# A change to a kernel

A Trainium2 kernel in raw Bass. Each change is traced through the code before it is run; then its result is given, and at the end why.

## The inputs

From the reference program:

~~~python
kernel_name = 'mk_sandwich_d1_jaxref_r8_631e5f'
~~~

The reference program's inputs, by name, type and shape:

~~~text
L0_attn_x: float32 [4, 512, 256]
L0_attn_Wq1: float32 [256, 128]
L0_attn_Wq2: float32 [128, 512]
L0_attn_Wk1: float32 [256, 128]
L0_attn_Wk2: float32 [128, 512]
L0_attn_Wv: float32 [256, 512]
L0_attn_Wo: float32 [512, 256]
L0_attn_norm_w: float32 [512]
L0_ffn_W1: float32 [6, 1024, 256]
L0_ffn_B1: float32 [6, 1024]
L0_ffn_W2: float32 [6, 256, 1024]
L0_ffn_B2: float32 [6, 256]
L0_ffn_LN_G: float32 [5, 256]
L0_ffn_LN_B: float32 [5, 256]
~~~

## The kernel

This version passes the check below. Parts that the changes do not touch are left out, as marked.

~~~python
import numpy as np
import concourse.bass as bass
from concourse import mybir
from contextlib import ExitStack
NT = 4
NB = 6
SPIN = 15
TAIL = 2
TOK = 512
TAIL = 2
LAG = 3
RING = 4
EARLY = 2
XR = 4
HR = 4
SR = 2
EPS_LN = 1e-5
EPS_RMS = 1e-6
A_AT = [0.0, 20.4, 55.5, 91.9]
A_LONG = [22.0, 31.5, 43.7, 43.1]
F_AT = 50.01
W_AT = 10.46
F_MIX = 5.97
F_STEP = 2.62
LASTS = {"sync": 0.45, "scalar": 0.62, "vector": 0.68, "gpsimd": 1.3, "tensor": 1.52,
         "_st": 0.41, "_mv": 0.16, "_nm": 0.6, "_rs": 1.05, "_ve": 0.22, "_ng": 0.22, "_nb": 0.22, "ms": 0.16,
         "turn": 0.6, "turned": 0.6, "zk": 0.84, "zq": 0.84, "rms": 0.6, "proj": 1.6, "ua": 1.07, "u": 0.62,
         "t1": 0.6, "t2": 0.72, "a": 0.73, "scan": 1.28, "olo": 0.8, "o": 0.68, "ssum": 1.36,
         "f_rs": 0.75, "f_nm": 0.41, "x1": 0.8, "ghi": 0.7, "gf": 0.66,
         "wp_hi": 1.06, "wv_hi": 1.06, "wo_hi": 1.06, "wq1_hi": 0.42, "wk1_hi": 0.42,
         "wp_lo": 1.45, "wq2_lo": 1.45, "wk2_lo": 1.45, "wv_lo": 2.4, "wo_lo": 2.4, "wq1_lo": 0.42, "wk1_lo": 0.8,
         "wo_scaled": 1.9, "wo_sum": 1.15, "wo_mean": 0.16, "bias": 0.23, "nw": 0.22,
         "sum1": 1.45, "sum2": 1.45, "mu": 0.27, "va": 0.27, "vae": 0.16, "rsd": 2.92, "nn": 0.74, "y": 0.74,
         "ft": 0.38, "inj": 1.9, "end": 1.6, "fin0": 0.41, "fin1": 0.75,
         "mhalf": 0.1, "quarter": 0.1, "half": 0.1, "one": 0.06, "warm": 2.9, "idle_in": 0.53, "spin": 5.7}
FREE = {"sync": 0.0, "scalar": 0.11, "vector": 0.09, "gpsimd": 0.05, "tensor": 0.16}
HOP = 0.07
LAND = 2.1
RATE = 2.4e5
def arrange(queues, ring_free, slot_free, moved):
    todo = {e: sorted(q, key=lambda o: (o[0], o[1])) for e, q in queues.items()}
    order = {e: [] for e in queues}
    clock = {e: 0.0 for e in queues}
    ends, issued = {}, set()
    banks, bank_of, prior = [None] * (RING + EARLY), {}, {}
    shut = set()
    slots, slot_of = [None] * XR, {}
    wire = 0.0
    def kept(who):
        if who[0] != "mm1":
            return shut
        last = who[1] == 4 * NB - 1
        return shut | set(range(RING - 2 if last else RING, RING + EARLY))
    def lasts(e, done):
        if done is None:
            return LASTS[e] if e != "gpsimd" else 0.69
        return LASTS.get(done[0], LASTS.get(done[0][-3:], LASTS[e]))
    def free(places, freed_by, but=()):
        found = None
        for i, who in enumerate(places):
            if i in but:
                continue
            if who is None:
                at = 0.0
            elif freed_by[who] in ends:
                at = ends[freed_by[who]] + HOP
            else:
                continue
# ... lines 69 to 71 left out
    def start(e, o):
        t = clock[e]
        for w in o[2]:
            if w[0] == "after":
                if w[1] not in issued:
                    return None
            elif w[0] == "ring":
                f = free(banks, ring_free, kept(w[1]))
                if f is None:
                    return None
                t = max(t, f[0])
                if w[1][0] == "turn" and w[1][1:3] not in slot_of:
                    f = free(slots, slot_free)
                    if f is None:
                        return None
# ... lines 87 to 89 left out
            elif w[0] == "give":
                f = free(slots, slot_free)
                if f is None:
                    return None
                t = max(t, f[0])
            elif w[0] == "claim":
                f = free(banks[w[1]:w[1] + 1], ring_free)
                if f is None:
                    return None
                t = max(t, f[0])
            elif w in ends:
                t = max(t, ends[w] + HOP)
# ... lines 102 to 104 left out
    while any(todo.values()):
# ... lines 106 to 141 left out
        if done:
            issued.add(done)
            ends[done] = t + spent
            if done in moved:
                wire = max(wire, t + spent) + moved[done] / RATE
                ends[done] = wire + LAND
        todo[e].remove(o)
        order[e].append(o)
    return order, bank_of, slot_of, prior
def f_key(g):
    return F_AT + F_MIX * min(g, 16) + F_STEP * max(g - 16, 0)
def sandwich(nc, x, wq1, wk1, wq2, wk2, wv, wo, nw, w1, b1, w2, b2, lng, lnb, ident_in, out):
    f32 = mybir.dt.float32
    f32r = mybir.dt.float32r
    ALU = mybir.AluOpType
    ACT = mybir.ActivationFunctionType
    ctx = ExitStack()
    with ctx:
        def sb(name, shape, dt=f32):
            return ctx.enter_context(nc.sbuf_tensor(name, shape, dt))
        X = sb("X", [128, NT, 4, 256])
        R = sb("R", [128, NT, 4, 256])
        XH = sb("XH", [128, XR, 2, TOK], f32r)
        XL = sb("XL", [128, XR, 2, TOK], f32r)
        WH = sb("WH", [128, 2, 4096], f32r)
        WL = sb("WL", [128, 2, 4096], f32r)
        STG = sb("STG", [128, SR, 1024])
        HH = sb("HH", [128, HR, TOK], f32r)
        HL = sb("HL", [128, HR, TOK], f32r)
        BS = sb("BS", [128, NB * 2])
        LG = sb("LG", [128, NB * 2 - 2])
        LB = sb("LB", [128, NB * 2 - 2])
        SA = sb("SA", [128, TOK])
        TB = sb("TB", [128, TOK])
        MB = sb("MB", [128, 2, TOK])
# ... lines 177 to 180 left out
        MU = sb("MU", [128, 16])
        VS = sb("VS", [128, 16])
        VN = sb("VN", [128, 16])
        RN = sb("RN", [128, 16])
        FB = sb("FB", [128, TOK])
        AB = sb("AB", [128, 2, TOK])
        KB = sb("KB", [128, 2, TOK])
        QB = sb("QB", [128, 4, TOK])
        SB = sb("SB", [128, 4, TOK])
        UH = sb("UH", [128, 2, TOK], f32r)
        UL = sb("UL", [128, 2, TOK], f32r)
        OH = sb("OH", [128, 2, TOK], f32r)
        OL = sb("OL", [128, 2, TOK], f32r)
        B1 = sb("B1", [128, NB * 8])
        NW = sb("NW", [128, 4])
        ID = sb("ID", [128, 128])
        ONE = sb("ONE", [128, 1])
        WARM = sb("WARM", [128, 1])
        QU = sb("QU", [128, 1])
        MH = sb("MH", [128, 16])
        ST = sb("ST", [128, NT, 4, 6])
        MV = sb("MV", [128, NT, 4, 2])
        VE = sb("VE", [128, NT, 4])
        RS = sb("RS", [128, NT, 4])
        MS = sb("MS", [128, NT, 4])
        NM = sb("NM", [128, NT, 4])
        NBS = sb("NBS", [128, NT, 4])
        HALF = sb("HALF", [128, 1])
        BK = [ctx.enter_context(nc.psum_tensor(f"BK{i}", [128, TOK], f32)) for i in range(8)]
        PA = [BK[6], BK[7]]
        ACC = [[BK[4], BK[5]], [BK[6], BK[7]]]
        SUMS = nc.dram_tensor("sums", (4 * NB, 2, 128, 16), f32, kind="Internal").ap()
        queues = {e: [] for e in ("sync", "scalar", "vector", "gpsimd", "tensor")}
        sems, place = {}, {}
        ring_free, slot_free = {}, {}
        bank_of, slot_of, moved = {}, {}, {}
        def op(engine, key, waits, emit, done=None, step=1):
            queues[engine].append((key, len(queues[engine]), waits, emit, done, step))
        def product(key, waits, emit, done, freed):
            ring_free[done] = freed
            op("tensor", key, [*waits, ("ring", done)], lambda e: emit(e, bank_of[done]), done)
        def load(key, dst, src, name, waits=(), engine="sync"):
            moved[name] = 4 * int(np.prod(dst.shape))
            op(engine, key, waits, lambda e: e.dma_start(dst, src), name, 16)
        AW = {"q1": 0, "k1": 256, "q2": 512, "k2": 1024, "v": 1536, "o": 2560}
        raw = {"q1": R[:, 3, 0, :], "k1": R[:, 3, 1, :],
# ... lines 227 to 232 left out
        for c in range(4):
            load(-100 + c, X[:, 0, c, :], x[0][:, c, :], (f"ldx0{c}",),
                 engine="sync" if c % 2 == 0 else "scalar")
        for w, key in (("q1", -97), ("k1", -96), ("q2", -93), ("k2", -92), ("v", -91)):
            load(key, raw[w], srcs[w], ("ldw_" + w,))
        load(-95, ID[:, :], ident_in, ("ldid",))
        for t in range(1, NT):
            load(-80 + t, X[:, t, :, :], x[t], (f"ldx{t}",))
        load(-85, NW[:, :], nw, ("ldnw",))
        load(-84, raw["o"], srcs["o"], ("ldw_o",))
        load(-70, B1[:, :], b1, ("ldb1",))
        load(-69, BS[:, :], b2, ("ldb2",))
        load(-68, LG[:, :], lng, ("ldlg",))
        load(-67, LB[:, :], lnb, ("ldlb",))
        op("vector", -100, [], lambda e: e.memset(ONE[:, :], 1.0), ("one",))
        op("gpsimd", -100, [], lambda e: e.memset(MH[:, :], -0.5), ("mhalf",))
# ... lines 249 to 252 left out
        def spin(e):
            for i in range(SPIN):
                r = e.matmul(PA[1][:, :], OH[:, 0, 0:128], OH[:, 0, :], start=True, stop=True)
            return r
        op("tensor", -100, [("idle_in",)], spin, ("spin",))
        op("scalar", -96.5, [("one",)], lambda e: e.activation(WARM[:, :], ONE[:, :], ACT.Gelu), ("warm",))
        def split(key, src, hi, lo, name, ready, hi_waits=(), lo_waits=(), lo_engine="gpsimd"):
            op("scalar", key, [*ready, *hi_waits],
               lambda e: e.activation(hi, src, ACT.Copy), (name + "_hi",))
            op(lo_engine, key + 0.5, [(name + "_hi",), *ready, *lo_waits],
               lambda e: e.tensor_tensor(lo, src, hi.bitcast(f32), ALU.subtract), (name + "_lo",))
        for w, key in (("q1", -60), ("k1", -59), ("q2", -12.6), ("k2", -12.4), ("v", -12.2)):
            a, early = AW[w], w in ("q1", "k1")
            split(key, raw[w], WH[:, 1, a:a + size[w]], WL[:, 1, a:a + size[w]], "w" + w, [("ldw_" + w,)],
                  hi_waits=[("after", ("xhi", "l1", 0, 1))] if w == "v" else [],
                  lo_waits=[("f_nm", c) for c in range(4)], lo_engine="vector" if early else "gpsimd")
        op("gpsimd", -2, [("ldw_o",), ("nw",)],
# ... lines 270 to 274 left out
        def piece(p):
            b, i = (p - 1) // 4, (p - 1) % 4
            src = (w1 if i < 2 else w2)[b][:, (i % 2) * 1024:(i % 2) * 1024 + 1024]
            return b, i, src, 1024 * i
        for p in range(1, 1 + 4 * NB):
# ... lines 280 to 307 left out
        op("gpsimd", 5.0, [("ldb2",), ("ldlb",)],
           lambda e: e.tensor_tensor(BS[:, 2:], BS[:, 2:], LB[:, :], ALU.add), ("bias",))
        def feat(t, k):
            return R[:, t, :, k * 128:(k + 1) * 128]
        def by_chunk(ap):
            return ap.rearrange("p (c m) -> p c m", c=4)
        def stats(key, name, t, src, ready, gap=0.0):
            for c in range(4):
                op("vector", key + gap * c, [w for w in ready(c)],
# ... lines 317 to 333 left out
            op("gpsimd", key + gap * 4 + 0.7, [(name + "_rs", t), (name + "_ng", t)],
               lambda e: e.tensor_tensor(NBS[:, t, :], NM[:, t, :], RS[:, t, :], ALU.mult), (name + "_nb", t))
        def norm(key, name, t, dst, src, gap=0.0, extra=()):
            for c in range(4):
                op("scalar", key + gap * c, [(name + "_nb", t), (name + "_rs", t), *extra],
                   lambda e, c=c: e.activation(dst[:, c, :], src(c), ACT.Identity, bias=NBS[:, t, c:c + 1],
                                               scale=RS[:, t, c:c + 1]),
                   (name + "_nm", t, c))
        def first_norm(K, src, ready):
            for c in range(4):
                op("vector", K + 0.4 * c, ready(c), lambda e, c=c: e.bn_stats(ST[:, 0, c, :], src(c)), ("f_st", c))
# ... lines 345 to 358 left out
            for k in range(2):
                def tr(e, bank, cs, k=k):
                    for c in cs:
                        m = e.transpose(bank[:, c * 128:(c + 1) * 128], R[:, 0, c, k * 128:(k + 1) * 128], ID[:, :])
                    return m
# ... lines 364 to 371 left out
                op("vector", K + 7 + 0.1 * k, [("xhi", "l1", 0, k), ("slot", "l1", 0)],
                   lambda e, k=k, ev=ev: e.tensor_tensor(XL[:, slot_of["l1", 0], k, :], bank_of[ev][:, :],
                                                         XH[:, slot_of["l1", 0], k, :].bitcast(f32), ALU.subtract),
                   ("xlo", "l1", 0, k))
        def turn(key, name, t, ready, last_use, gap=1.2):
            slot_free[name, t] = last_use
            for k in range(2):
                def tr(e, bank, k=k):
                    for c in range(4):
                        m = e.transpose(bank[:, c * 128:(c + 1) * 128], R[:, t, c, k * 128:(k + 1) * 128], ID[:, :])
                    return m
                ev = ("turn", name, t, k)
                product(key + gap * k, [*ready, ("ldid",)], tr, ev, ("xlo", name, t, k))
                op("scalar", key + gap * k + 0.8, [ev, ("slot", name, t)],
                   lambda e, k=k, ev=ev: e.activation(XH[:, slot_of[name, t], k, :], bank_of[ev][:, :], ACT.Copy),
                   ("xhi", name, t, k))
                if name == "l3":
                    op("scalar", key + gap * k + 1.3, [ev, ("after", ("xhi", name, t, k))],
                       lambda e, k=k, ev=ev: e.activation(feat(t, k), by_chunk(bank_of[ev][:, :]), ACT.Copy),
                       ("xn", t, k))
                op("vector", key + gap * k + 1.5,
                   [("xhi", name, t, k), ("slot", name, t)] + ([("xn", t, k)] if name == "l3" else []),
                   lambda e, k=k, ev=ev: e.tensor_tensor(XL[:, slot_of[name, t], k, :], bank_of[ev][:, :],
                                                         XH[:, slot_of[name, t], k, :].bitcast(f32), ALU.subtract),
                   ("xlo", name, t, k))
        def xt(name, t, k):
            return XH[:, slot_of[name, t], k, :], XL[:, slot_of[name, t], k, :]
        def mm3(e, dst, pairs, first=True, last=True, fresh=None):
            todo = []
            for (sh, sl), (mh, ml) in pairs:
                todo += [(sl, mh), (sh, ml), (sh, mh)]
            for i, (s, m) in enumerate(todo):
                r = e.matmul(dst, s, m, start=first and i == 0, stop=last and i == len(todo) - 1)
            return r
        def w_att(name, a, n):
            a += AW[name]
            return WH[:, 1, a:a + n], WL[:, 1, a:a + n]
        for t in range(NT):
            A, LONG = A_AT[t], A_LONG[t]
            def x_of(c, t=t):
                return X[:, t, c, :]
            def p_of(c):
                return PA[c // 2][:, (c % 2) * 256:(c % 2) * 256 + 256]
# ... lines 415 to 426 left out
                def up_hi(e, bank, w=w, t=t):
                    for k in range(2):
                        (wh, wl), (xh, xl) = w_att(w, 128 * k, 128), xt("l1", t, k)
                        e.matmul(bank[:, :], wl, xh, start=(k == 0), stop=False)
                        r = e.matmul(bank[:, :], wh, xh, start=False, stop=False)
                    return r
                def up_lo(e, w=w, t=t, half=half):
                    for k in range(2):
                        (wh, wl), (xh, xl) = w_att(w, 128 * k, 128), xt("l1", t, k)
                        r = e.matmul(bank_of[half][:, :], wh, xl, start=False, stop=(k == 1))
                    return r
# ... lines 438 to 456 left out
            for m in range(4):
                M = A + 2.0 + (LONG - 2) / 4 * m
                i = 4 * t + m
                p = i % 2
                def before(name, d=2, i=i):
                    return [(name, (i - d) // 4, (i - d) % 4)] if i >= d else []
                zk, v = ("zk", t, m), ("v", t, m)
                product(M, [("ulo", t, 1), ("wk2_lo",)],
                        lambda e, bank, m=m: mm3(e, bank[:, :], [(w_att("k2", 128 * m, 128), (UH[:, 1, :], UL[:, 1, :]))]),
                        zk, ("t1", t, m))
                product(M + 1.0, [("xlo", "l1", t, 1), ("wv_lo",), ("after", zk)],
                        lambda e, bank, m=m, t=t: mm3(e, bank[:, :], [(w_att("v", 512 * k + 128 * m, 128), xt("l1", t, k))
                                                                      for k in range(2)]),
                        v, ("o", t, m))
                ab, kb, qb, hb = AB[:, p, :], KB[:, p, :], QB[:, m, :], SB[:, m, :]
                op("scalar", M + 1.0, [zk, *before("t2", 1)],
                   lambda e, zk=zk: e.activation(FB[:, :], bank_of[zk][:, :], ACT.Tanh, scale=0.5), ("t1", t, m))
                op("scalar", M + 1.7, [("t1", t, m), ("quarter",), *before("kv"), *before("a")],
                   lambda e, kb=kb: e.activation(kb, FB[:, :], ACT.Tanh, scale=0.25, bias=QU[:, :]), ("t2", t, m))
                op("scalar", M + 2.4, [("t2", t, m), ("half",), *before("scan")],
                   lambda e, ab=ab, kb=kb: e.activation(ab, kb, ACT.Identity, scale=0.5, bias=HALF[:, :]), ("a", t, m))
                op("vector", M + 3.3, [v, ("t2", t, m)],
# ... lines 479 to 483 left out
                op("vector", M + 6.0, [("scan", t, m), ("q", t, m)],
                   lambda e, qb=qb, v=v: e.tensor_tensor(qb, qb, bank_of[v][:, :], ALU.mult), ("o", t, m))
                op("scalar", M + 7.4, [("o", t, m), *before("proj")],
                   lambda e, qb=qb, p=p: e.activation(OH[:, p, :], qb, ACT.Copy), ("ohi", t, m))
                op("scalar", M + 8.0, [("o", t, m)] + ([("rms", t - 1)] if t else []),
                   lambda e, qb=qb, hb=hb: e.activation(hb, qb, ACT.Square), ("osq", t, m))
                op("vector", M + 8.1, [("o", t, m), ("ohi", t, m), *before("proj")],
                   lambda e, qb=qb, p=p: e.tensor_tensor(OL[:, p, :], qb, OH[:, p, :].bitcast(f32), ALU.subtract),
                   ("olo", t, m))
                def proj(e, p=p, m=m):
                    wh, wl = w_att("o", 256 * m, 256)
                    for c in range(4):
                        oh, ol = (h[:, p, c * 128:(c + 1) * 128] for h in (OH, OL))
                        dst = PA[c // 2][:, (c % 2) * 256:(c % 2) * 256 + 256]
                        for i, (s, w) in enumerate(((ol, wh), (oh, wl), (oh, wh))):
                            r = e.matmul(dst, s, w, start=(m == 0 and c % 2 == 0 and i == 0),
                                         stop=(m == 3 and i == 2), skip_group_check=True)
                    return r
                op("tensor", M + 8.8, [("olo", t, m), ("ohi", t, m), ("wo_lo",)]
                   + ([("after", ("proj", t, m - 1))] if m else [("l2_nm", t - 1, c) for c in range(4)] if t else []), proj, ("proj", t, m))
            for m in range(1, 4):
                op("gpsimd", A + 2.0 + (LONG - 2) / 4 * m + 8.6,
                   [("osq", t, m), ("osq", t, 0) if m == 1 else ("ssum", t, m - 1)],
                   lambda e, m=m: e.tensor_tensor(SB[:, 0, :], SB[:, 0, :], SB[:, m, :], ALU.add), ("ssum", t, m))
            def rms(e, bank):
                for c in range(4):
                    r = e.matmul(bank[:, c:c + 1], SB[:, 0, c * 128:(c + 1) * 128], ONE[:, :],
                                 start=(c == 0), stop=True, skip_group_check=True)
                return r
            Z = M + 9.5
# ... lines 514 to 518 left out
            norm(Z + 4.5, "l2", t, R[:, t], p_of, 0.3, [("turned", k) if t == 0 else ("turn", "l1", t, k) for k in range(2)])
            for c in range(4):
                op("gpsimd", Z + 5.5 + 0.6 * c, [("l2_nm", t, c)],
                   lambda e, t=t, c=c: e.tensor_tensor(X[:, t, c, :], X[:, t, c, :], R[:, t, c, :], ALU.add),
                   ("x1", t, c))
            stats(Z + 7, "l3", t, x_of, lambda c, t=t: [("x1", t, c)], 0.4)
            norm(Z + 11.5, "l3", t, R[:, t], x_of, 0.3, [("x1", t, c) for c in range(4)])
            turn(Z + 13, "l3", t, [("l3_nm", t, c) for c in range(4)], ("mm1", t, 7))
        def gather(key, n, s, part, whole, ready, free):
            put, got = (f"put{s + 1}", n), (f"got{s + 1}", n)
            load(key, SUMS[n, s], part, put, [ready])
            src = SUMS[n, s].rearrange("(g q) b -> q g b", g=4)
            for h in range(4):
                load(key + 2.5 + 0.1 * h, whole[32 * h:32 * h + 32], src, got if h == 3 else (f"{got[0]}{'abc'[h]}", n),
                     [put, *free])
        def layer_norm(E, n, b, t):
            p, name = n % 2, f"f{b}"
            def before(*names):
                return [(x[:-1], n - 1, 1) if x in ("nn1", "ctr1") else (x, n - 1) for x in names if n]
            op("gpsimd", E + 1.5, [("y", n, 0), ("y", n, 1), *before("tr2")],
               lambda e: e.tensor_tensor(by_chunk(SA[:, :]), feat(t, 0), feat(t, 1), ALU.add), ("sum1", n))
            op("vector", E + 3.2, [("sum1", n), *before("red2")], lambda e: e.transpose(TB[:, :], SA[:, :]), ("tr1", n))
            op("vector", E + 3.9, [("tr1", n)],
               lambda e: e.tensor_reduce(P1[:, p, :], TB[:, :].rearrange("p (b f) -> p b f", f=32),
                                         mybir.AxisListType.X, ALU.add), ("red1", n))
            gather(E + 4.8, n, 0, P1[:, p, :], G1[:, p], ("red1", n), before("tot1"))
            op("vector", E + 9.8, [("got1", n), *before("mub")],
               lambda e: e.tensor_reduce(MU[:, :], G1[:, p].rearrange("p g b -> p b g"), mybir.AxisListType.X, ALU.add),
               ("tot1", n))
            op("vector", E + 10.2, [("tot1", n), *before("ctr1")],
               lambda e: e.transpose(MB[:, 0, :].rearrange("p (b f) -> p b f", f=32),
                                     MU[:, :].unsqueeze(2).to_broadcast([128, 16, 32])), ("mub", n))
            for k in range(2):
                op("vector", E + 11 + 0.7 * k, [("mub", n)],
                   lambda e, k=k: e.scalar_tensor_tensor(feat(t, k), by_chunk(MB[:, 0, :]), -1.0 / 256, feat(t, k),
                                                         ALU.mult, ALU.add), ("ctr", n, k))
                op("scalar", E + 12 + 0.7 * k, [("ctr", n, k), ("red1", n) if k else ("tr1", n)],
                   lambda e, k=k: e.activation(by_chunk((SA, TB)[k][:, :]), feat(t, k), ACT.Square), ("sqr", n, k))
            op("gpsimd", E + 13.5, [("sqr", n, 0), ("sqr", n, 1)],
               lambda e: e.tensor_tensor(SA[:, :], SA[:, :], TB[:, :], ALU.add), ("sum2", n))
            op("vector", E + 15.2, [("sum2", n)], lambda e: e.transpose(TB[:, :], SA[:, :]), ("tr2", n))
            op("vector", E + 15.9, [("tr2", n)],
               lambda e: e.tensor_reduce(P2[:, p, :], TB[:, :].rearrange("p (b f) -> p b f", f=32),
                                         mybir.AxisListType.X, ALU.add), ("red2", n))
            gather(E + 16.8, n, 1, P2[:, p, :], G2[:, p], ("red2", n), before("tot2"))
            op("vector", E + 21.8, [("got2", n), *before("vae")],
               lambda e: e.tensor_reduce(VS[:, :], G2[:, p].rearrange("p g b -> p b g"), mybir.AxisListType.X, ALU.add),
               ("tot2", n))
            op("vector", E + 22.1, [("tot2", n)] + before("rsd"),
               lambda e: e.tensor_scalar(VN[:, :], VS[:, :], 1.0 / 256, EPS_LN, ALU.mult, ALU.add), ("vae", n))
            op("gpsimd", E + 22.5, [("vae", n), ("mhalf",)] + before("rsb"),
               lambda e: e.tensor_tensor(RN[:, :], VN[:, :], MH[:, :], ALU.pow), ("rsd", n))
            op("vector", E + 25.5, [("rsd", n), *before("nn1")],
               lambda e: e.transpose(MB[:, 1, :].rearrange("p (b f) -> p b f", f=32),
                                     RN[:, :].unsqueeze(2).to_broadcast([128, 16, 32])), ("rsb", n))
            slot_free[name, t] = ("mm1", n + 4, 7)
            for k in range(2):
                g, s = LG[:, 2 * b + k:2 * b + k + 1], LB[:, 2 * b + k:2 * b + k + 1]
                op("vector", E + 26.2 + 0.7 * k, [("rsb", n), ("ldlg",), ("sqr", n, k)],
                   lambda e, k=k, g=g: e.scalar_tensor_tensor(feat(t, k), feat(t, k), g, by_chunk(MB[:, 1, :]),
                                                              ALU.mult, ALU.mult), ("nn", n, k))
                op("scalar", E + 27 + 0.7 * k, [("nn", n, k), ("ldlb",), ("slot" if k else "give", name, t)],
                   lambda e, k=k, s=s: e.activation(by_chunk(XH[:, slot_of[name, t], k, :]), feat(t, k),
                                                    ACT.Identity, bias=s), ("xhi", name, t, k))
                op("vector", E + 27.8 + 0.7 * k, [("xhi", name, t, k)],
                   lambda e, k=k, s=s: e.scalar_tensor_tensor(
                       by_chunk(XL[:, slot_of[name, t], k, :]), feat(t, k), s,
                       by_chunk(XH[:, slot_of[name, t], k, :].bitcast(f32)), ALU.add, ALU.subtract),
                   ("xlo", name, t, k))
        END = [ACC[0][0], ACC[0][1], BK[RING - 2], BK[RING - 1]]
        ends = []
        def inject(K, n, t, b):
            for k in range(2):
                op("scalar", K - 12 + 0.7 * k, [("xlo", f"f{b - 1}", t, k), ("bias",), ("ldb2",)],
                   lambda e, k=k: e.activation(feat(t, k), feat(t, k), ACT.Identity,
                                               bias=BS[:, 2 * b + k:2 * b + k + 1]), ("res", k))
            def put(e):
                for c in range(4):
                    for k in range(2):
                        r = e.matmul(END[c][:, 128 * k:128 * k + 128], feat(t, k)[:, c, :], ID[:, :],
                                     start=(k == 0), stop=False, skip_group_check=True)
                return r
            op("tensor", K, [("res", 0), ("res", 1), *(("z_nm", n - 2, c) for c in range(4)),
                             ("claim", RING - 2), ("claim", RING - 1)], put, ("inj", n))
        def last_tile(E, n, t, b):
            done = [(x, n, j) for j in range(8 - TAIL, 8) for x in ("hlo", "ghi")]
            done += [("wp_lo", 3 + 4 * b + i, h) for i in range(2) for h in range(2)]
            for c in range(4):
                def both(e, c=c):
                    for f in ends[8 - TAIL:]:
                        r = f(e, chunks=(c,))
                    return r
                K = E + 1.4 * c
                op("tensor", E - 2 + 0.5 * c, [*done, ("after", ("mm2", n, 7 - TAIL) if c == 0 else ("end", c - 1))],
                   both, ("end", c))
                half = AB[:, c // 2, 256 * (c % 2):256 * (c % 2) + 256]
                op("vector", K + 0.4, [("end", c)], lambda e, c=c: e.bn_stats(ST[:, t, c, :], END[c][:, 0:256]), ("z_st", n, c))
                op("vector", K + 0.5, [("z_st", n, c)], lambda e, c=c: e.bn_aggr(MV[:, t, c, :], ST[:, t, c, :]), ("z_mv", n, c))
                op("gpsimd", K + 0.8, [("z_mv", n, c)],
                   lambda e, c=c: e.tensor_scalar(VE[:, t, c:c + 1], MV[:, t, c, 1:2], EPS_LN, 1.0, ALU.add, ALU.mult),
                   ("z_ve", n, c))
                op("gpsimd", K + 0.9, [("z_ve", n, c), ("mhalf",)],
                   lambda e, c=c: e.tensor_tensor(RS[:, t, c:c + 1], VE[:, t, c:c + 1], MH[:, 0:1], ALU.pow),
                   ("z_rs", n, c))
                op("scalar", K + 0.8, [("z_mv", n, c)],
                   lambda e, c=c: e.activation(MS[:, t, c:c + 1], MV[:, t, c, 0:1], ACT.Copy, scale=-1.0), ("z_ng", c))
                op("scalar", K + 0.9, [("z_ng", c), ("end", c)],
                   lambda e, c=c, half=half: e.activation(half, END[c][:, 0:256], ACT.Identity, bias=MS[:, t, c:c + 1]),
                   ("z_ct", c))
                op("vector", K + 2.0, [("z_ct", c), ("z_rs", n, c), ("inj", n)],
                   lambda e, c=c, half=half: e.scalar_tensor_tensor(R[:, t, c, :], half, RS[:, t, c:c + 1], X[:, t, c, :],
                                                                    ALU.mult, ALU.add), ("fin0", t, c))
                load(K + 3, out[t][:, c, :], R[:, t, c, :], ("stored", t, c), [("fin0", t, c)])
        for n in range(4 * NB):
            b, t = n // 4, n % 4
            src = "l3" if b == 0 else f"f{b - 1}"
            acc = 0 if n < 2 else (n + 1) % 2
            for j in range(8):
                g = 8 * n + j
                K = f_key(g)
                def at(name, d, g=g):
                    return [(name, (g - d) // 8, (g - d) % 8)] if g >= d else []
                ev = ("mm1", n, j)
                if j == 0:
                    steps2 = []
                def mm1(e, bank, b=b, t=t, j=j, src=src):
                    return mm3(e, bank[:, :], [((WH[:, b % 2, 1024 * k + 128 * j:1024 * k + 128 * j + 128],
                                                 WL[:, b % 2, 1024 * k + 128 * j:1024 * k + 128 * j + 128]),
                                                xt(src, t, k)) for k in range(2)])
                product(K, [("xlo", src, t, 1), *(("wp_lo", 1 + 4 * b + i, h) for i in range(2) for h in range(2))], mm1, ev, ("hlo", n, j))
                hs = g % HR
                bias = B1[:, 8 * b + j:8 * b + j + 1]
                op("scalar", K + 1.5, [("mm1", n, j), *at("mm2", HR), ("ldb1",)],
                   lambda e, ev=ev, hs=hs, bias=bias: e.activation(HH[:, hs, :], bank_of[ev][:, :], ACT.Gelu, bias=bias),
                   ("ghi", n, j))
                op("scalar", K + 2.2, [("mm1", n, j), ("after", ("ghi", n, j))],
                   lambda e, ev=ev, bias=bias: e.activation(bank_of[ev][:, :], bank_of[ev][:, :], ACT.Gelu, bias=bias),
                   ("gf", n, j))
# ... lines 657 to 659 left out
                def mm2(e, b=b, j=j, hs=hs, acc=acc):
                    for k in range(2):
                        a = 2048 + 256 * j + 128 * k
                        wh, wl = WH[:, b % 2, a:a + 128], WL[:, b % 2, a:a + 128]
                        for i, (w, h) in enumerate(((wl, HH), (wh, HH), (wh, HL))):
                            r = e.matmul(ACC[acc][k][:, :], w, h[:, hs, :], start=(j == 0 and i == 0),
                                         stop=(j == 7 and i == 2))
                    return r
                def by_token(e, chunks=range(4), b=b, j=j, hs=hs):
                    a = 2048 + 256 * j
                    wh, wl = WH[:, b % 2, a:a + 256], WL[:, b % 2, a:a + 256]
                    for c in chunks:
                        hh, hl = (h[:, hs, c * 128:(c + 1) * 128] for h in (HH, HL))
                        for i, (h, w) in enumerate(((hh, wl), (hh, wh), (hl, wh))):
                            r = e.matmul(END[c][:, 0:256], h, w, start=False, stop=(j == 7 and i == 2),
                                         skip_group_check=True)
                    return r
                free = [("after", ("mm2", n, j - 1))]
                if j == 0:
                    free = ([("claim", RING + i) for i in range(EARLY)] if n == 0 else
                            [("l2_nm", NT - 1, c) for c in range(4)] if n == 2 else
                            [("y", max(n - 2, n // 2), k) for k in range(2)] if n < 4 * NB - 2 else
                            [("z_nm", n - 2, c) for c in range(4)])
                if n == 4 * NB - 1:
                    ends.append(by_token)
                    if j == 0:
                        inject(f_key(g + LAG) + 1.2, n, t, b)
                        free = [("after", ("inj", n))]
                    if j >= 8 - TAIL:
                        continue
                    mm2 = by_token
                op("tensor", f_key(g + LAG) + 1.3, [("hlo", n, j), ("ghi", n, j), *(("wp_lo", 3 + 4 * b + i, h) for i in range(2) for h in range(2)), *free],
                   mm2, ("mm2", n, j))
            E = f_key(8 * n + 7 + LAG) + 3.0
            if n == 4 * NB - 1:
                last_tile(E, n, t, b)
                continue
            for k in range(2):
                op("vector", E + 0.7 * k, [("mm2", n, 7), ("ldb2",), ("bias",)],
                   lambda e, t=t, k=k, acc=acc, b=b: e.scalar_tensor_tensor(
                       feat(t, k), by_chunk(ACC[acc][k][:, :]), BS[:, 2 * b + k:2 * b + k + 1], feat(t, k),
                       ALU.add, ALU.add), ("y", n, k))
            if b < NB - 1:
                layer_norm(E, n, b, t)
                continue
            def token(c, acc=acc):
                return ACC[acc][c // 2][:, (c % 2) * 256:(c % 2) * 256 + 256]
            for c in range(4):
                def tr(e, t=t, c=c, token=token):
                    for k in range(2):
                        m = e.transpose(token(c)[:, 128 * k:128 * k + 128], feat(t, k)[:, c, :], ID[:, :])
                    return m
                K = E + 2 + 1.3 * c
                op("tensor", K, [("y", n, k) for k in range(2)], tr, ("ft", n, c))
                seen = ("ft", n, c | 1)
                op("vector", K + 0.5, [seen], lambda e, t=t, c=c, token=token: e.bn_stats(ST[:, t, c, :], token(c)),
                   ("z_st", n, c))
                op("vector", K + 0.9, [("z_st", n, c)],
                   lambda e, t=t, c=c: e.bn_aggr(MV[:, t, c, :], ST[:, t, c, :]), ("z_mv", n, c))
                op("gpsimd", K + 1.2, [("z_mv", n, c)],
                   lambda e, t=t, c=c: e.tensor_scalar(VE[:, t, c:c + 1], MV[:, t, c, 1:2], EPS_LN, 1.0, ALU.add, ALU.mult),
                   ("z_ve", n, c))
                op("gpsimd", K + 1.3, [("z_ve", n, c), ("mhalf",)],
                   lambda e, t=t, c=c: e.tensor_tensor(RS[:, t, c:c + 1], VE[:, t, c:c + 1], MH[:, 0:1], ALU.pow),
                   ("z_rs", n, c))
                op("vector", K + 2.0, [("z_rs", n, c), *(("ft", n, d) for d in range(4))],
                   lambda e, t=t, c=c, token=token: e.tensor_scalar(R[:, t, c, :], token(c), MV[:, t, c, 0:1],
                                                                    RS[:, t, c:c + 1], ALU.subtract, ALU.mult),
                   ("z_nm", n, c))
                eng = "gpsimd" if c % 2 else "vector"
                op(eng, K + 2.5, [("z_nm", n, c)],
                   lambda e, t=t, c=c: e.tensor_tensor(R[:, t, c, :], R[:, t, c, :], X[:, t, c, :], ALU.add),
                   (f"fin{c % 2}", t, c))
                load(K + 3, out[t][:, c, :], R[:, t, c, :], ("stored", t, c), [(f"fin{c % 2}", t, c)])
        op("sync", 1e9, [("stored", NT - 1, 3)], lambda e: None)
        order, banks, slots, prior = arrange(queues, ring_free, slot_free, moved)
        bank_of.update((d, BK[i]) for d, i in banks.items())
        slot_of.update(slots)
        owner = {}
        for e, q in order.items():
            for key, _, waits, emit, done, step in q:
# ... lines 741 to 743 left out
                if s not in sems:
                    sems[s] = [ctx.enter_context(nc.semaphore("s_" + s)), 0]
                    owner[s] = e
                assert owner[s] == e, s
                sems[s][1] += step
                place[done] = sems[s][1]
        def resolve(w):
            return prior[w] if w[0] in ("ring", "slot", "claim", "give") else None if w[0] == "after" else w
        def issue(eng, name):
            seen = {}
            for key, _, waits, emit, done, step in order[name]:
                for w in waits:
                    w = resolve(w)
                    if w is None:
                        continue
                    s, v = w[0], place[w]
                    if seen.get(s, 0) < v:
                        seen[s] = v
                        eng.wait_ge(sems[s][0], v)
                last = emit(eng)
                if done is not None:
                    last.then_inc(sems[done[0]][0], step)
        block = ctx.enter_context(nc.Block())
        @block.sync
        def _(eng):
            issue(eng, "sync")
        @block.scalar
        def _(eng):
            issue(eng, "scalar")
        @block.vector
        def _(eng):
            issue(eng, "vector")
        @block.gpsimd
        def _(eng):
            issue(eng, "gpsimd")
        @block.tensor
        def _(eng):
            issue(eng, "tensor")
def kernel(**inputs):
    import concourse.bacc as bacc
    from concourse.bass_utils import run_bass_kernel_spmd
    a = {k[3:]: np.asarray(v) for k, v in inputs.items()}
    feat = {
        "x": a["attn_x"].reshape(4, 4, 128, 256).transpose(0, 2, 1, 3),
        "wq1": a["attn_Wq1"].reshape(2, 128, 128).transpose(1, 0, 2).reshape(128, 256),
# ... lines 789 to 804 left out
    for name, v in feat.items():
        v = np.ascontiguousarray(v)
        arrays[f"in_{name}"] = v
        args.append(nc.dram_tensor(f"in_{name}", v.shape, mybir.dt.from_np(v.dtype), kind="ExternalInput").ap())
    out = nc.dram_tensor("out_0", (4, 128, 4, 256), mybir.dt.float32, kind="ExternalOutput").ap()
    sandwich(nc, *args, out)
    r = run_bass_kernel_spmd(nc, [arrays], core_ids=[0])
    got = np.asarray(r.results[0]["out_0"])
    return got.transpose(0, 2, 1, 3).reshape(4, 512, 256)
~~~

## The check

Each version is built for the chip and then run in the instruction-level simulator with its race detector on. The run must end, and the outputs must be finite and agree with the reference within bounds. A version can fail by a data race, a semaphore race, a deadlock, NaN or inf, wrong values, a read of memory that it has not written, or a refusal by the build. The simulator fills memory that was never written with NaN and refuses most reads of bytes that still belong to an earlier tile.

## Change 1, to the kernel above

~~~diff
--- before.py
+++ after.py
@@ -31,7 +31,7 @@
          "wp_lo": 1.45, "wq2_lo": 1.45, "wk2_lo": 1.45, "wv_lo": 2.4, "wo_lo": 2.4, "wq1_lo": 0.42, "wk1_lo": 0.8,
          "wo_scaled": 1.9, "wo_sum": 1.15, "wo_mean": 0.16, "bias": 0.23, "nw": 0.22,
          "sum1": 1.45, "sum2": 1.45, "mu": 0.27, "va": 0.27, "vae": 0.16, "rsd": 2.92, "nn": 0.74, "y": 0.74,
-         "ft": 0.38, "inj": 1.9, "end": 1.6, "fin0": 0.41, "fin1": 0.75,
+         "ft": 0.38, "pre": 0.4, "end": 1.6, "fin0": 0.41, "fin1": 0.75,
          "mhalf": 0.1, "quarter": 0.1, "half": 0.1, "one": 0.06, "warm": 2.9, "idle_in": 0.53, "spin": 5.7}
 FREE = {"sync": 0.0, "scalar": 0.11, "vector": 0.09, "gpsimd": 0.05, "tensor": 0.16}
 HOP = 0.07
@@ -209,6 +209,7 @@
         BK = [ctx.enter_context(nc.psum_tensor(f"BK{i}", [128, TOK], f32)) for i in range(8)]
         PA = [BK[6], BK[7]]
         ACC = [[BK[4], BK[5]], [BK[6], BK[7]]]
+        TURNS = nc.dram_tensor("turns", (3, TOK, 256), f32, kind="Internal").ap()
         SUMS = nc.dram_tensor("sums", (4 * NB, 2, 128, 16), f32, kind="Internal").ap()
         queues = {e: [] for e in ("sync", "scalar", "vector", "gpsimd", "tensor")}
         sems, place = {}, {}
@@ -525,12 +526,11 @@
             norm(Z + 11.5, "l3", t, R[:, t], x_of, 0.3, [("x1", t, c) for c in range(4)])
             turn(Z + 13, "l3", t, [("l3_nm", t, c) for c in range(4)], ("mm1", t, 7))
         def gather(key, n, s, part, whole, ready, free):
-            put, got = (f"put{s + 1}", n), (f"got{s + 1}", n)
+            put = (f"put{s + 1}", n)
             load(key, SUMS[n, s], part, put, [ready])
             src = SUMS[n, s].rearrange("(g q) b -> q g b", g=4)
             for h in range(4):
-                load(key + 2.5 + 0.1 * h, whole[32 * h:32 * h + 32], src, got if h == 3 else (f"{got[0]}{'abc'[h]}", n),
-                     [put, *free])
+                load(key + 2.5 + 0.1 * h, whole[32 * h:32 * h + 32], src, (f"got{s + 1}", n, h), [put, *free])
         def layer_norm(E, n, b, t):
             p, name = n % 2, f"f{b}"
             def before(*names):
@@ -542,7 +542,7 @@
                lambda e: e.tensor_reduce(P1[:, p, :], TB[:, :].rearrange("p (b f) -> p b f", f=32),
                                          mybir.AxisListType.X, ALU.add), ("red1", n))
             gather(E + 4.8, n, 0, P1[:, p, :], G1[:, p], ("red1", n), before("tot1"))
-            op("vector", E + 9.8, [("got1", n), *before("mub")],
+            op("vector", E + 9.8, [("got1", n, 3), *before("mub")],
                lambda e: e.tensor_reduce(MU[:, :], G1[:, p].rearrange("p g b -> p b g"), mybir.AxisListType.X, ALU.add),
                ("tot1", n))
             op("vector", E + 10.2, [("tot1", n), *before("ctr1")],
@@ -561,7 +561,7 @@
                lambda e: e.tensor_reduce(P2[:, p, :], TB[:, :].rearrange("p (b f) -> p b f", f=32),
                                          mybir.AxisListType.X, ALU.add), ("red2", n))
             gather(E + 16.8, n, 1, P2[:, p, :], G2[:, p], ("red2", n), before("tot2"))
-            op("vector", E + 21.8, [("got2", n), *before("vae")],
+            op("vector", E + 21.8, [("got2", n, 3), *before("vae")],
                lambda e: e.tensor_reduce(VS[:, :], G2[:, p].rearrange("p g b -> p b g"), mybir.AxisListType.X, ALU.add),
                ("tot2", n))
             op("vector", E + 22.1, [("tot2", n)] + before("rsd"),
@@ -587,19 +587,27 @@
                    ("xlo", name, t, k))
         END = [ACC[0][0], ACC[0][1], BK[RING - 2], BK[RING - 1]]
         ends = []
+        def to_tokens(key, who, place, t, tmp, ready):
+            rows = TURNS[place].rearrange("(b j) f -> j b f", j=32)
+            for k in range(2):
+                op("vector", key + 0.7 * k, ready(k), lambda e, k=k: e.transpose(by_chunk(tmp[k]), feat(t, k)), ("swap", *who, k))
+                for g in range(4):
+                    a = 128 * k + 32 * g
+                    load(key + 1 + 0.7 * k + 0.1 * g, rows[:, :, a:a + 32],
+                         tmp[k][32 * g:32 * g + 32].rearrange("j (b i) -> j b i", i=32), (f"away{place}", k, g), [("swap", *who, k)])
+            load(key + 6, R[:, t, :, :], TURNS[place].rearrange("(c p) f -> p c f", c=4), ("tokens", *who),
+                 [(f"away{place}", 1, 3)])
         def inject(K, n, t, b):
             for k in range(2):
                 op("scalar", K - 12 + 0.7 * k, [("xlo", f"f{b - 1}", t, k), ("bias",), ("ldb2",)],
                    lambda e, k=k: e.activation(feat(t, k), feat(t, k), ACT.Identity,
                                                bias=BS[:, 2 * b + k:2 * b + k + 1]), ("res", k))
-            def put(e):
-                for c in range(4):
-                    for k in range(2):
-                        r = e.matmul(END[c][:, 128 * k:128 * k + 128], feat(t, k)[:, c, :], ID[:, :],
-                                     start=(k == 0), stop=False, skip_group_check=True)
-                return r
-            op("tensor", K, [("res", 0), ("res", 1), *(("z_nm", n - 2, c) for c in range(4)),
-                             ("claim", RING - 2), ("claim", RING - 1)], put, ("inj", n))
+            to_tokens(K - 10, ("last",), 2, t, [QB[:, k, :] for k in range(2)],
+                      lambda k: [("res", k), *((x, NT - 1, k) for x in ("ohi", "osq", "olo"))])
+            for c in range(4):
+                op("scalar", K - 1 + 0.2 * c, [("tokens", "last"), *(("y", n - 2, k) for k in range(2)),
+                                               *([("claim", RING - 4 + c)] if c >= 2 else [])],
+                   lambda e, c=c: e.activation(END[c][:, 0:256], R[:, t, c, :], ACT.Copy), ("pre", c))
         def last_tile(E, n, t, b):
             done = [(x, n, j) for j in range(8 - TAIL, 8) for x in ("hlo", "ghi")]
             done += [("wp_lo", 3 + 4 * b + i, h) for i in range(2) for h in range(2)]
@@ -625,7 +633,7 @@
                 op("scalar", K + 0.9, [("z_ng", c), ("end", c)],
                    lambda e, c=c, half=half: e.activation(half, END[c][:, 0:256], ACT.Identity, bias=MS[:, t, c:c + 1]),
                    ("z_ct", c))
-                op("vector", K + 2.0, [("z_ct", c), ("z_rs", n, c), ("inj", n)],
+                op("vector", K + 2.0, [("z_ct", c), ("z_rs", n, c), ("pre", c)],
                    lambda e, c=c, half=half: e.scalar_tensor_tensor(R[:, t, c, :], half, RS[:, t, c:c + 1], X[:, t, c, :],
                                                                     ALU.mult, ALU.add), ("fin0", t, c))
                 load(K + 3, out[t][:, c, :], R[:, t, c, :], ("stored", t, c), [("fin0", t, c)])
@@ -678,13 +686,12 @@
                 if j == 0:
                     free = ([("claim", RING + i) for i in range(EARLY)] if n == 0 else
                             [("l2_nm", NT - 1, c) for c in range(4)] if n == 2 else
-                            [("y", max(n - 2, n // 2), k) for k in range(2)] if n < 4 * NB - 2 else
-                            [("z_nm", n - 2, c) for c in range(4)])
+                            [("y", max(n - 2, n // 2), k) for k in range(2)])
                 if n == 4 * NB - 1:
                     ends.append(by_token)
                     if j == 0:
                         inject(f_key(g + LAG) + 1.2, n, t, b)
-                        free = [("after", ("inj", n))]
+                        free = [("pre", c) for c in range(4)]
                     if j >= 8 - TAIL:
                         continue
                     mm2 = by_token
@@ -704,15 +711,24 @@
                 continue
             def token(c, acc=acc):
                 return ACC[acc][c // 2][:, (c % 2) * 256:(c % 2) * 256 + 256]
+            if t < 2:
+                to_tokens(E + 1.5, ("tile", t), t, t, [SA[:, :], TB[:, :]],
+                          lambda k, n=n, t=t: [("y", n, k), ("red2", 4 * NB - 5)] + ([("away0", 1, 3)] if t else []))
+                def token(c, t=t):
+                    return R[:, t, c, :]
             for c in range(4):
                 def tr(e, t=t, c=c, token=token):
                     for k in range(2):
                         m = e.transpose(token(c)[:, 128 * k:128 * k + 128], feat(t, k)[:, c, :], ID[:, :])
                     return m
                 K = E + 2 + 1.3 * c
-                op("tensor", K, [("y", n, k) for k in range(2)], tr, ("ft", n, c))
-                seen = ("ft", n, c | 1)
-                op("vector", K + 0.5, [seen], lambda e, t=t, c=c, token=token: e.bn_stats(ST[:, t, c, :], token(c)),
+                if t < 2:
+                    seen = all_in = [("tokens", "tile", t)]
+                    K += 12
+                else:
+                    op("tensor", K, [("y", n, k) for k in range(2)], tr, ("ft", n, c))
+                    seen, all_in = [("ft", n, c | 1)], [("ft", n, d) for d in range(4)]
+                op("vector", K + 0.5, seen, lambda e, t=t, c=c, token=token: e.bn_stats(ST[:, t, c, :], token(c)),
                    ("z_st", n, c))
                 op("vector", K + 0.9, [("z_st", n, c)],
                    lambda e, t=t, c=c: e.bn_aggr(MV[:, t, c, :], ST[:, t, c, :]), ("z_mv", n, c))
@@ -722,7 +738,7 @@
                 op("gpsimd", K + 1.3, [("z_ve", n, c), ("mhalf",)],
                    lambda e, t=t, c=c: e.tensor_tensor(RS[:, t, c:c + 1], VE[:, t, c:c + 1], MH[:, 0:1], ALU.pow),
                    ("z_rs", n, c))
-                op("vector", K + 2.0, [("z_rs", n, c), *(("ft", n, d) for d in range(4))],
+                op("vector", K + 2.0, [("z_rs", n, c), *all_in],
                    lambda e, t=t, c=c, token=token: e.tensor_scalar(R[:, t, c, :], token(c), MV[:, t, c, 0:1],
                                                                     RS[:, t, c:c + 1], ALU.subtract, ALU.mult),
                    ("z_nm", n, c))
~~~

### Trace

1. The diff, in order.
 - `LASTS`: `"inj"` becomes `"pre"`; a planning number only.
 - `TURNS`: internal DRAM tensor, (3, 512, 256) fp32.
 - `gather`: the names `got1a/b/c`, `got1` become one semaphore `got1` with keys (n, h); `got2` likewise. `tot1` and `tot2` wait on h = 3.
 - `to_tokens`: vector `swap`, eight `away{place}` DMAs, one `tokens` DMA back into R.
 - `inject`: the identity matmuls go; `swap` into QB, then scalar `pre` copies write END[c] = BK4, BK5, BK2, BK3.
 - `last_tile`: `fin0` waits `("pre", c)` in place of `inj`.
 - mm2 `free`: the `z_nm` arm goes; n = 23 waits on four `pre`.
 - Final tiles t < 2: PE transposes replaced by `to_tokens` through SA/TB; statistics read R.

2. `gather`. Four loads of one n each add 16 to `got1`, and `tot1` waits on `place[("got1", n, 3)]`. Keys rise by 0.1 with h and all four have the same waits, so for n = 0 the target is 64, for n = 1 128, for n = 19 1280. Can a later load fill the count early? The loads of n+1 wait `before("tot1")`, which is `("tot1", n)`, and that op has itself waited for the full count of n. So only one n is in flight per semaphore. The total of 64 requires all four, which is stricter than the previous wait on the h = 3 semaphore alone. The DMA rule in the Trainium skill, that only the full count means landed, is met.

3. Semaphore names. Each is `done[0]`, one owner each by `assert owner[s] == e, s`: `pre` scalar, `swap` vector, `away0..2` and `tokens` sync. Six are added; `inj` and six of the `got` names go, so the count falls by one. The lines 741 to 743 that derive `s` are left out, but `issue` waits on `w[0]`, which fits.

4. Values through `to_tokens`. `feat(t, k)` is [128, 4, 128], feature on the partition, token 128c+m on the free axis. A 32×32 block transpose gives tmp[32g+j, 32b+i] = feat[32g+i, token 32b+j]; the inner run of 128 is four whole blocks, so chunk edges do not split one. `rows` is [32, 16, 256] and `rows[:, :, a:a + 32]` is [32, 16, 32], as is the source. It stores TURNS[32b+j, 128k+32g+i], the right token and feature. The readback `"(c p) f -> p c f"` gives R[p, t, c, f] with token 128c+p, [128, 4, 256] on both sides. For k=1, g=3, a = 224 and the slice ends at 256: in bounds. Every row and column of a place is written before it is read.

5. Order inside `to_tokens`. `tokens` waits on `away` (1,3), the eighth by key (1.0 to 1.3, then 1.7 to 2.0), so 128 on that place's own semaphore: all eight must land. `away` k=1 waits on both swaps by count. Thus the overwrite of R[:, t] follows both reads of it, and the DRAM read follows the writes.

6. SA and TB for tiles 0 and 1. Their last earlier users are n = 19: `tr2` reads SA, `red2` reads TB. The wait `("red2", 4 * NB - 5)` names n = 19. Tile 1 adds `("away0", 1, 3)`, 128 counts, so tile 0's DMAs have read both buffers. This closes.

7. QB for the last tile. QB[:, k] was last read in attention by `ohi`, `osq`, `olo` of t = 3, m = k, all waited on. The data read is `feat(3, k)` after `("res", k)`, and `res` waits on `xlo` of f4, the last reader of the unbiased values. QB[:, 0] and QB[:, 1] are not touched later in the printed lines.

8. Do the matmuls add to the `pre` data? `by_token` has `start=False` on columns 0:256. The Trainium skill's PSUM page says ScalarE writes neither set nor clear the written bits, and a matmul without the first flag adds only where the bit is set. So who set them? In BK4 and BK5, mm2 of n = 21 (acc = 22 % 2 = 0) wrote all 512 columns on 128 partitions; its `start` is only at j=0, i=0, and later passes leave the bits set. In BK2 and BK3 the ring's last products are mm1 outputs [128, 512]; the first matmul clears and sets the whole bank. The narrow `rms` outputs, which leave most bits clear, belong to attention, long before. A nonzero seed is warned against because a clear bit overwrites it; here the bits are set, so the seed is added to. The bank choice itself lies in the omitted part of `arrange`; `kept` bars mm1 of n = 23 from banks 2 and 3, and 184 earlier products cycle over four banks.

9. When may `pre` write? For BK4/BK5 it waits on `("y", 21, k)`, both the readers of ACC[0]. Tile 1 (n = 21) no longer transposes into ACC[0], so `z_nm` is not needed. For c = 2 and 3 `("claim", RING - 4 + c)` is banks 2 and 3, and `resolve` turns each into the `hlo` that freed it; `gf`, also a writer there, precedes that `hlo`. The fp32 scalar write to PSUM is legal. mm2 of n = 23, j = 0 waits for all four `pre`; later j follow on TensorE, and `end` follows those, so no bank has two engines at once.

10. The freed mm2 wait. n = 22 uses acc 1 and now waits `("y", max(20, 11), k)`. n = 20 has t = 0, whose transposes into ACC[1] are gone, so `y` is the last reader. n = 21 waits on y of 19, as before. n = 22 itself (t = 2) keeps its transposes in ACC[1], which nothing takes after it.

11. Tiles 0 and 1 after the readback. `bn_stats` waits on `("tokens", "tile", t)`; `token(c)` is bound as R[:, t, c, :] before the lambdas capture it. `z_nm` is in place, 256 columns, after `z_rs`, which comes after the statistics. `fin` then adds X and the store follows. For the last tile, `fin0` overwrites R[:, 3, c] after `pre` c has read it.

12. `tokens` is shared by three DMAs. Can `("tokens", "tile", 1)`, count 32, be met by the third? Keys: n = 21 gives E = 572.97, readback near 580.5, its `z_st` near 587.5; the last tile's swap is at key 584.75 and its readback at 590.75. So the vector may issue the last swap before it waits for tile 1. Tiles 0 and 1 are apart: tile 0's `z_st` (566.5) precedes tile 1's swap (574.5) on the vector.

13. How much does that matter? The Trainium skill warns that two DMAs in flight on one semaphore can let a count pass early. All three go from the sync queue with eight `away` DMAs and a completed wait between the second and third by key. The earlier `gather` bears on how the check counts: `tot1` read all 128 partitions of G1 after waiting on only the last of four DMAs of one queue, and that version passes. That indicates that completions of one issuing queue are taken as ordered, under which 32 is reached by the first two. The hazard may remain as a residual on hardware terms, not a certain failure.

14. Weighing. Shapes, element mapping, buffer reuse and accumulation close. The riskiest new access is the `pre` write into END followed by `start=False`; it is closed by the full-width earlier matmuls and `free = [("pre", c) for c in range(4)]`. What remains is a semaphore race over `tokens`, possible but not certain, and the unseen part of `arrange`. The forecast is a pass, with the semaphore race next.

Verdict before the run: it passes the check (chance of passing: 76 in 100).

### Result

The version passed the check. It also gave the right result on a Trainium2 chip.

## Why change 1 passed

A near version failed with a semaphore race:

~~~text
SemaphoreRace: DVE (I-2550) waits for semaphore $120 s_got1 >= 16, which can be met by SP (I-81) (incremented it to 16) and also by SP (I-84) (incremented it to 64): on hardware the wait may pass after either.
~~~

From that version to this one:

~~~diff
--- before.py
+++ after.py
@@ -543,5 +543,5 @@
                                          mybir.AxisListType.X, ALU.add), ("red1", n))
             gather(E + 4.8, n, 0, P1[:, p, :], G1[:, p], ("red1", n), before("tot1"))
-            op("vector", E + 9.8, [*(("got1", n, h) for h in range(4)), *before("mub")],
+            op("vector", E + 9.8, [("got1", n, 3), *before("mub")],
                lambda e: e.tensor_reduce(MU[:, :], G1[:, p].rearrange("p g b -> p b g"), mybir.AxisListType.X, ALU.add),
                ("tot1", n))
@@ -562,5 +562,5 @@
                                          mybir.AxisListType.X, ALU.add), ("red2", n))
             gather(E + 16.8, n, 1, P2[:, p, :], G2[:, p], ("red2", n), before("tot2"))
-            op("vector", E + 21.8, [*(("got2", n, h) for h in range(4)), *before("vae")],
+            op("vector", E + 21.8, [("got2", n, 3), *before("vae")],
                lambda e: e.tensor_reduce(VS[:, :], G2[:, p].rearrange("p g b -> p b g"), mybir.AxisListType.X, ALU.add),
                ("tot2", n))
@@ -595,7 +595,7 @@
                     a = 128 * k + 32 * g
                     load(key + 1 + 0.7 * k + 0.1 * g, rows[:, :, a:a + 32],
-                         tmp[k][32 * g:32 * g + 32].rearrange("j (b i) -> j b i", i=32), ("away", *who, k, g), [("swap", *who, k)])
+                         tmp[k][32 * g:32 * g + 32].rearrange("j (b i) -> j b i", i=32), (f"away{place}", k, g), [("swap", *who, k)])
             load(key + 6, R[:, t, :, :], TURNS[place].rearrange("(c p) f -> p c f", c=4), ("tokens", *who),
-                 [("away", *who, k, g) for k in range(2) for g in range(4)])
+                 [(f"away{place}", 1, 3)])
         def inject(K, n, t, b):
             for k in range(2):
@@ -714,5 +714,5 @@
             if t < 2:
                 to_tokens(E + 1.5, ("tile", t), t, t, [SA[:, :], TB[:, :]],
-                          lambda k, n=n, t=t: [("y", n, k), ("red2", 4 * NB - 5)] + ([("away", "tile", t - 1, k, g) for g in range(4)] if t else []))
+                          lambda k, n=n, t=t: [("y", n, k), ("red2", 4 * NB - 5)] + ([("away0", 1, 3)] if t else []))
                 def token(c, t=t):
                     return R[:, t, c, :]
~~~

The easiest place to break is the four gather loads that now share `got1` (and `got2`). In the near version the reduction waited for every h. `issue` emits a wait whenever `seen.get(s, 0) < v`, so h = 0 became a wait for 16 while all four loads could be in flight. The message names that pair: the wait can be met by SP I-81, which raises the count to 16, and also by SP I-84, which raises it to 64. Here `[("got1", n, 3), *before("mub")]` asks only for the total: 64 for n = 0, 64(n + 1) after that. The loads of n + 1 wait for `("tot1", n)`, so no later load can fill the count.

The Trainium skill's DMA page gives the rule: with DMAs in flight on one semaphore, only the full sum means that all data landed. The message applies the same rule.

`to_tokens` follows it too. The near version waited at each step of one `away` semaphore and would likely have met the same refusal. Now `(f"away{place}", 1, 3)` asks for all eight, 128, on a semaphore of its own.

The seeded accumulation holds because earlier full-width matmuls left the bits set in BK4 and BK5, and likely in BK2 and BK3, whose placement rests on left-out lines of `arrange`.

The trace in hindsight. The forecast was right; steps 2 and 5 decided it by demanding the totals 64 and 128.

Step 13 is false in "completions of one issuing queue are taken as ordered". In the near version SP issues both I-81 and I-84, and the message says that either may satisfy the wait. So "32 is reached by the first two" has no support from it either.

The `tokens` doubt of step 12 belongs to this passing version. The checker did not report it; whether the left-out lines of `arrange` put tile 1's wait before the last swap is not shown, and the one correct chip run does not prove the order.

Steps 3, 8 and 9 rest partly on left-out lines: the semaphore naming, the ring's bank choice, and what `hlo` waits for.

To carry over. When several DMAs are put on one semaphore, check that each wait asks for the sum of all that can be in flight together, and that no later DMA on it can start before that wait has passed or the DMAs that it counts have landed. Issue from one queue does not make an intermediate count safe.
